# A change to a kernel

A Trainium2 kernel in Tile for eight cores. Each change is traced through the code before it is run; then its result is given, and at the end why.

## The inputs

From the reference program:

~~~python
kernel_name = 'mk_prb_d1_jaxref_r8_114a4e'
~~~

The reference program's inputs, by name, type and shape, before any split over the cores:

~~~text
L0_attn_x: bfloat16 [4, 512, 256]
L0_attn_wq: bfloat16 [256, 2048]
L0_attn_w_down: bfloat16 [256, 128]
L0_attn_w_up: bfloat16 [128, 4096]
L0_attn_wo: bfloat16 [2048, 256]
L0_ffn_gate_w: bfloat16 [8, 256]
L0_ffn_w1: bfloat16 [8, 256, 176]
L0_ffn_w2: bfloat16 [8, 176, 256]
L0_ffn_w3: bfloat16 [8, 256, 176]
L0_ffn_sw1: bfloat16 [256, 176]
L0_ffn_sw2: bfloat16 [176, 256]
L0_ffn_sw3: bfloat16 [256, 176]
~~~

## The kernel

This version passes the check below.

~~~python
import numpy as np
import ml_dtypes
import concourse.bass as bass
import concourse.tile as tile
from concourse import mybir
from concourse.masks import make_identity
from concourse.kernels.custom_comms.operand import get_peer_info
from concourse.libnrt import ArmIdentity
BF = mybir.dt.bfloat16
F32 = mybir.dt.float32
U32 = mybir.dt.uint32
ACTF = mybir.ActivationFunctionType
ALU = mybir.AluOpType
ET = mybir.EngineType
def input_shard_spec():
    return {
        "L0_attn_x": (("core_a", "core_b"), None, None),
        "L0_attn_wq": (None, "hbm"),
        "L0_attn_w_up": (None, "hbm"),
        "L0_attn_wo": ("hbm", None),
        "L0_ffn_w1": ("hbm", None, None),
        "L0_ffn_w3": ("hbm", None, None),
        "L0_ffn_w2": ("hbm", None, None),
        "L0_ffn_sw1": (None, "hbm"),
        "L0_ffn_sw3": (None, "hbm"),
        "L0_ffn_sw2": ("hbm", None),
    }
def rope_tables():
    inv = 1.0 / 10000.0 ** (np.arange(0, 128, 2, dtype=np.float32) / np.float32(128))
    ang = np.arange(512, dtype=np.float32)[:, None] * inv[None, :].astype(np.float32)
    cos = np.cos(ang).T
    sin = np.sin(ang).T
    cos = np.concatenate([cos, cos], 0).astype(ml_dtypes.bfloat16)
    sin = np.concatenate([sin, sin], 0).astype(ml_dtypes.bfloat16)
    return np.ascontiguousarray(np.stack([cos, sin], 1))
def kernel(tc, ins, outs):
    nc = tc.nc
    x = ins["L0_attn_x"]
    out = outs[0]
    pid = nc.vector.partition_id()
    cs_dram = nc.inline_tensor(rope_tables(), name="rope_cs")
    from contextlib import ExitStack
    with ExitStack() as st:
        cpool = st.enter_context(tc.sbuf_pool(name="const", bufs=1))
        wpool = st.enter_context(tc.sbuf_pool(name="weights", bufs=1))
        apool = st.enter_context(tc.sbuf_pool(name="acts", bufs=1))
        rpool = st.enter_context(tc.sbuf_pool(name="rope", bufs=2))
        ppool = st.enter_context(tc.sbuf_pool(name="probs", bufs=2))
        opool = st.enter_context(tc.sbuf_pool(name="onorm", bufs=3))
        psp = st.enter_context(tc.psum_pool(name="ps", bufs=8))
        def smt():
            return psp.tile([128, 512], F32, name="bank")
        x_sb = apool.tile([128, 4, 256], BF, name="x_sb")
        xv = x.rearrange("b (i p) d -> p (b i) d", p=128)
        nc.sync.dma_start(x_sb[:, 0:2, :], xv[:, 0:2, :])
        nc.scalar.dma_start(x_sb[:, 2:4, :], xv[:, 2:4, :])
        wd = wpool.tile([128, 2, 128], BF, name="wd")
        nc.sync.dma_start(wd[:], ins["L0_attn_w_down"].rearrange("(p k) c -> p k c", k=2))
        gw_sb = wpool.tile([8, 256], BF, name="gw_sb")
        nc.sync.dma_start(gw_sb[:], ins["L0_ffn_gate_w"][:, :])
        wup = wpool.tile([128, 8, 2, 128], BF, name="wup")
        nc.sync.dma_start(wup[:].rearrange("p h s c -> p (h s c)"), ins["L0_attn_w_up"][:, :])
        wq = wpool.tile([128, 2, 1024], BF, name="wq")
        nc.sync.dma_start(wq[:], ins["L0_attn_wq"].rearrange("(p k) c -> p k c", k=2))
        cs = wpool.tile([128, 2, 512], BF, name="cs")
        nc.sync.dma_start(cs[:], cs_dram[:, :, :])
        w1 = wpool.tile([128, 4, 2, 176], BF, name="w1")
        w3 = wpool.tile([128, 4, 2, 176], BF, name="w3")
        sw1 = wpool.tile([128, 2, 88], BF, name="sw1")
        sw3 = wpool.tile([128, 2, 88], BF, name="sw3")
        nc.sync.dma_start(w1[:], ins["L0_ffn_w1"].rearrange("e (p k) h -> p e k h", k=2))
        nc.sync.dma_start(w3[:], ins["L0_ffn_w3"].rearrange("e (p k) h -> p e k h", k=2))
        nc.sync.dma_start(sw1[:], ins["L0_ffn_sw1"].rearrange("(p k) h -> p k h", k=2))
        nc.sync.dma_start(sw3[:], ins["L0_ffn_sw3"].rearrange("(p k) h -> p k h", k=2))
        wo = wpool.tile([128, 8, 256], BF, name="wo")
        nc.sync.dma_start(wo[:], ins["L0_attn_wo"].rearrange("(h p) d -> p h d", p=128))
        w2 = wpool.tile([128, 7, 256], BF, name="w2")
        w2f = ins["L0_ffn_w2"].rearrange("e h d -> (e h) d")
        sw2 = ins["L0_ffn_sw2"]
        nc.sync.dma_start(w2[:, 0:5, :], w2f[0:640, :].rearrange("(j p) d -> p j d", p=128))
        nc.sync.dma_start(w2[0:64, 5, :], w2f[640:704, :])
        nc.sync.dma_start(w2[64:128, 5, :], sw2[0:64, :])
        nc.sync.dma_start(w2[0:24, 6, :], sw2[64:88, :])
        scr = cpool.tile([128, 2], F32, name="scr")
        nc.vector.memset(scr[:], 1.0)
        nc.scalar.activation(scr[:, 0:1], scr[:, 1:2], ACTF.Sqrt)
        ident = cpool.tile([128, 128], BF, name="ident")
        make_identity(nc, ident[:])
        warm = cpool.tile([128, 512], BF, name="warm")
        nc.gpsimd.memset(warm[:], 0.0)
        wps = smt()
        def warmup(n):
            for _ in range(n):
                nc.tensor.matmul(wps[:], lhsT=warm[:, 0:128], rhs=warm[:], start=True, stop=True)
        warmup(4)
        negm = cpool.tile([128, 896], F32, name="negm")
        nc.gpsimd.memset(negm[:], 0.0)
        nc.gpsimd.affine_select(negm[:], negm[:], pattern=[[-1, 896]], compare_op=ALU.is_ge, fill=-1e37, base=384, channel_multiplier=1)
        ones = cpool.tile([128, 128], BF, name="ones")
        nc.vector.memset(ones[:], 1.0)
        iota8 = cpool.tile([128, 8], F32, name="iota8")
        nc.gpsimd.iota(iota8[:], pattern=[[1, 8]], base=0, channel_multiplier=0, allow_small_or_imprecise_dtypes=True)
        iown = cpool.tile([128, 4], F32, name="iown")
        nc.vector.tensor_copy(iown[:], iota8[:, bass.ds((pid % 2) * 4, 4)])
        ckv1 = apool.tile([128, 4, 129], BF, name="ckv1")
        nc.vector.memset(ckv1[:, :, 128:129], 1.0)
        def tr_x(src, dst, eng):
            v = src[:].rearrange("p i (d k) -> p i k d", k=2)
            for h in range(2):
                ps = smt()
                pb = ps[:].bitcast(BF)[:, 0:512].rearrange("p (k t) -> p k t", k=2)
                for i in range(2):
                    for k in range(2):
                        nc.tensor.transpose(pb[:, k, i * 128 : (i + 1) * 128], v[:, 2 * h + i, k, :], ident[:])
                eng[h](dst[:, :, h * 256 : h * 256 + 256], pb)
        xT = apool.tile([128, 2, 512], BF, name="xT")
        tr_x(x_sb, xT, [nc.scalar.copy, nc.scalar.copy])
        warmup(4)
        stats = apool.tile([128, 4, 6], F32, name="stats")
        mv = apool.tile([128, 4, 2], F32, name="mv")
        for i in range(4):
            nc.vector.bn_stats(stats[:, i, :], x_sb[:, i, :])
            nc.vector.bn_aggr(mv[:, i, :], stats[:, i, :])
        vare = apool.tile([128, 4], F32, name="vare")
        nc.vector.tensor_scalar(vare[:], mv[:, :, 1], 1e-5, None, ALU.add)
        sd = apool.tile([128, 4], F32, name="sd")
        nc.scalar.activation(sd[:], vare[:], ACTF.Sqrt)
        rstd = apool.tile([128, 4], F32, name="rstd")
        nc.vector.reciprocal(rstd[:], sd[:])
        xn = apool.tile([128, 4, 256], BF, name="xn")
        for i in range(4):
            nc.vector.tensor_scalar(xn[:, i, :], x_sb[:, i, :], mv[:, i, 0:1], rstd[:, i : i + 1], ALU.subtract, ALU.mult)
        scr2 = cpool.tile([128, 1], F32, name="scr2")
        nc.scalar.activation(scr2[:], sd[:, 0:1], ACTF.Exp, scale=-1.0)
        xnT = apool.tile([128, 2, 512], BF, name="xnT")
        tr_x(xn, xnT, [nc.vector.tensor_copy, nc.vector.tensor_copy])
        gwT = apool.tile([128, 2, 8], BF, name="gwT")
        gps = smt()
        gpb = gps[:].bitcast(BF)[:, 0:16].rearrange("p (k e) -> p k e", k=2)
        gv = gw_sb[:].rearrange("e (d k) -> e k d", k=2)
        for k in range(2):
            nc.tensor.transpose(gpb[:, k, :], gv[:, k, :], ident[0:8, 0:8])
        nc.vector.tensor_copy(gwT[:], gpb)
        lps = smt()
        for k in range(2):
            nc.tensor.matmul(lps[:, 32:40], lhsT=ones[:], rhs=gwT[:, k, :], start=(k == 0), stop=(k == 1))
        for i in range(4):
            for k in range(2):
                nc.tensor.matmul(
                    lps[:, i * 8 : i * 8 + 8], lhsT=xT[:, k, i * 128 : (i + 1) * 128], rhs=gwT[:, k, :], start=(k == 0), stop=(k == 1)
                )
        mG = apool.tile([128, 4, 8], F32, name="mG")
        nc.vector.tensor_tensor(
            mG[:], lps[:, 32:40].unsqueeze(1).to_broadcast([128, 4, 8]), mv[:, :, 0:1].to_broadcast([128, 4, 8]), ALU.mult
        )
        lg = apool.tile([128, 4, 8], F32, name="lg")
        nc.vector.tensor_tensor(lg[:], lps[:, 0:32].rearrange("p (i e) -> p i e", e=8), mG[:], ALU.subtract)
        lg2 = apool.tile([128, 4, 8], F32, name="lg2")
        nc.vector.tensor_tensor(lg2[:], lg[:], rstd[:].unsqueeze(2).to_broadcast([128, 4, 8]), ALU.mult)
        eg = apool.tile([128, 4, 8], F32, name="eg")
        nc.scalar.activation(eg[:], lg2[:], ACTF.Exp, scale=-1.0)
        nc.vector.tensor_scalar(eg[:], eg[:], 1.0, None, ALU.add)
        sg = apool.tile([128, 4, 8], F32, name="sg")
        nc.vector.reciprocal(sg[:], eg[:])
        mx = apool.tile([128, 4, 8], F32, name="mx")
        mi = apool.tile([128, 4, 8], U32, name="mi")
        for i in range(4):
            nc.vector.max(mx[:, i, :], sg[:, i, :])
            nc.vector.max_index(mi[:, i, :], mx[:, i, :], sg[:, i, :])
        mif = apool.tile([128, 4, 2], F32, name="mif")
        nc.vector.tensor_copy(mif[:], mi[:, :, 0:2])
        den = apool.tile([128, 4], F32, name="den")
        nc.vector.scalar_tensor_tensor(den[:], mx[:, :, 0], 1e-20, mx[:, :, 1], ALU.add, ALU.add)
        rden = apool.tile([128, 4], F32, name="rden")
        nc.vector.reciprocal(rden[:], den[:])
        wts = apool.tile([128, 4, 2], F32, name="wts")
        nc.vector.scalar_tensor_tensor(
            wts[:], mx[:, :, 0:2], 1.25, rden[:].unsqueeze(2).to_broadcast([128, 4, 2]), ALU.mult, ALU.mult
        )
        eq = apool.tile([128, 4, 2, 4], F32, name="eq")
        nc.vector.tensor_tensor(
            eq[:], iown[:].unsqueeze(1).unsqueeze(1).to_broadcast([128, 4, 2, 4]), mif[:].unsqueeze(3).to_broadcast([128, 4, 2, 4]), ALU.is_equal
        )
        nc.vector.tensor_tensor(eq[:], eq[:], wts[:].unsqueeze(3).to_broadcast([128, 4, 2, 4]), ALU.mult)
        cown = apool.tile([128, 4, 4], F32, name="cown")
        nc.vector.tensor_tensor(cown[:], eq[:, :, 0, :], eq[:, :, 1, :], ALU.add)
        ckvT = apool.tile([128, 512], BF, name="ckvT")
        ps = smt()
        for k in range(2):
            nc.tensor.matmul(ps[:], lhsT=wd[:, k, :], rhs=xnT[:, k, :], start=(k == 0), stop=(k == 1))
        nc.scalar.copy(ckvT[:], ps[:])
        wk = wpool.tile([128, 4, 2, 2, 64], BF, name="wk")
        for s in range(2):
            nc.gpsimd.tensor_copy(wk[:, :, s], wup[:, :, 0, :].rearrange("p (g a) (c s) -> p g s a c", g=4, s=2)[:, :, s])
        wqv = wq[:].rearrange("p k (g c s) -> p k g s c", g=4, s=2)
        cos_b = cs[:, 0:1, :].to_broadcast([128, 2, 512])
        sin_b = cs[:, 1:2, :].to_broadcast([128, 2, 512])
        kr_all = apool.tile([128, 4, 2, 512], BF, name="kr_all")
        qr_all = apool.tile([128, 4, 2, 512], BF, name="qr_all")
        def rope(name, g, mm):
            raw = rpool.tile([128, 2, 512], BF, name=name + "raw", bufs=3)
            for h in range(2):
                ps = smt()
                mm(ps, h)
                nc.scalar.copy(raw[:, h, :], ps[:])
            A = rpool.tile([128, 2, 512], BF, name=name + "A")
            B = rpool.tile([128, 2, 512], BF, name=name + "B")
            nc.vector.tensor_tensor(A[:], raw[:], cos_b, ALU.mult)
            (nc.vector if g == 0 else nc.gpsimd).tensor_tensor(B[:], raw[:], sin_b, ALU.mult)
            rot = (kr_all if name == "k" else qr_all)[:, g]
            nc.vector.tensor_tensor(rot[:, 0, :], A[:, 0, :], B[:, 1, :], ALU.subtract)
            nc.vector.tensor_tensor(rot[:, 1, :], A[:, 1, :], B[:, 0, :], ALU.add)
            return rot
        def kproj(g):
            def mm(ps, h):
                nc.tensor.matmul(ps[:], lhsT=wk[:, g, h].rearrange("p a c -> p (a c)"), rhs=ckvT[:], start=True, stop=True)
            return rope("k", g, mm)
        def qproj(g):
            def mm(ps, h):
                for k in range(2):
                    nc.tensor.matmul(ps[:], lhsT=wqv[:, k, g, h, :], rhs=xnT[:, k, :], start=(k == 0), stop=(k == 1))
            return rope("q", g, mm)
        kr = [None] * 4
        qr = [None] * 4
        def proj(g):
            kr[g] = kproj(g)
            qr[g] = qproj(g)
        proj(0)
        ps = smt()
        for i in range(4):
            for k in range(2):
                nc.tensor.matmul(
                    ps[:, i * 128 : (i + 1) * 128], lhsT=xnT[:, k, i * 128 : (i + 1) * 128], rhs=wd[:, k, :], start=(k == 0), stop=(k == 1)
                )
        nc.scalar.copy(ckv1[:, :, 0:128], ps[:].rearrange("p (i c) -> p i c", c=128))
        gt = apool.tile([128, 4, 792], BF, name="gt")
        def moe_up(i, c):
            segs = (0, 1) if c == 0 else (2, 3)
            ts = slice(i * 128, (i + 1) * 128)
            hu = []
            for wt, swt in ((w1, sw1), (w3, sw3)):
                ps = smt()
                hu.append(ps)
                for k in range(2):
                    nc.tensor.matmul(
                        ps[:, 0:352].rearrange("p (e h) -> p e h", e=2),
                        lhsT=xnT[:, k, ts],
                        rhs=wt[:, segs[0] : segs[0] + 2, k, :],
                        start=(k == 0),
                        stop=(k == 1),
                    )
                if c == 1:
                    for k in range(2):
                        nc.tensor.matmul(ps[:, 352:440], lhsT=xnT[:, k, ts], rhs=swt[:, k, :], start=(k == 0), stop=(k == 1))
            hps, ups = hu
            width = 352 if c == 0 else 440
            th = opool.tile([128, 440], F32, name="th", bufs=2)
            nc.scalar.activation(th[:, 0:width], hps[:, 0:width], ACTF.Tanh, scale=0.5)
            sl = opool.tile([128, 440], BF, name="sl")
            nc.vector.scalar_tensor_tensor(sl[:, 0:width], th[:, 0:width], 1.0, hps[:, 0:width], ALU.add, ALU.mult)
            for n, e in enumerate(segs):
                nc.vector.scalar_tensor_tensor(
                    gt[:, i, e * 176 : e * 176 + 176],
                    ups[:, n * 176 : n * 176 + 176],
                    cown[:, i, e : e + 1],
                    sl[:, n * 176 : n * 176 + 176],
                    ALU.mult,
                    ALU.mult,
                )
            if c == 1:
                nc.vector.scalar_tensor_tensor(gt[:, i, 704:792], ups[:, 352:440], 0.5, sl[:, 352:440], ALU.mult, ALU.mult)
        gT = apool.tile([128, 7, 512], BF, name="gT")
        def gtr(m):
            w = 24 if m == 6 else 128
            ps = smt()
            pb = ps[:].bitcast(BF)[:, 0:512]
            for i in range(4):
                nc.tensor.transpose(pb[0:w, i * 128 : (i + 1) * 128], gt[:, i, m * 128 : m * 128 + w], ident[:])
            (nc.scalar.copy if m % 2 else nc.vector.tensor_copy)(gT[0:w, m, :], pb[0:w, :])
        wvT = wpool.tile([128, 8, 128], BF, name="wvT")
        wvo = wpool.tile([128, 8, 256], BF, name="wvo")
        def wvo_tr():
            ps = smt()
            pb = ps[:].bitcast(BF).rearrange("p (h l) -> p h l", h=8)
            for h in range(8):
                nc.tensor.transpose(pb[:, h, :], wup[:, h, 1, :], ident[:])
            nc.vector.tensor_copy(wvT[:], pb)
        def wvo_mm(g):
            ps = smt()
            pv = ps[:].rearrange("p (b d) -> p b d", d=256)
            for h in range(2):
                nc.tensor.matmul(pv[:, h, :], lhsT=wvT[:, g * 2 + h, :], rhs=wo[:, g * 2 + h, :], start=True, stop=True)
            nc.scalar.copy(wvo[:, g * 2 : g * 2 + 2, :], pv)
        oT = apool.tile([128, 8, 512], BF, name="oT")
        ri_all = apool.tile([128, 4, 4, 2], F32, name="ri_all")
        SCALE = 128.0 ** -0.5
        pts = [None] * 4
        POFF = [0, 512, 1024, 896]
        def scores(g):
            pt = ppool.tile([128, 2, 1280], BF, name="pt")
            pts[g] = pt
            for js in ((0,), (1, 3), (2,)):
                scs = [smt(), smt()]
                o0 = POFF[js[0]]
                n = 0
                for j in js:
                    w = 512 - 128 * j
                    for s in range(2):
                        for a in range(2):
                            pr = slice(a * 64, a * 64 + 64)
                            nc.tensor.matmul(
                                scs[a][:, n : n + w],
                                lhsT=kr[g][pr, s, j * 128 : (j + 1) * 128],
                                rhs=qr[g][pr, s, j * 128 : 512],
                                start=(s == 0),
                                stop=(s == 1),
                            )
                    n += w
                for a in range(2):
                    nc.scalar.activation(pt[:, a, o0 : o0 + n], scs[a][:, 0:n], ACTF.Exp, scale=SCALE)
                for j in js:
                    dg = pt[:, :, POFF[j] : POFF[j] + 128]
                    nc.gpsimd.affine_select(dg, dg, pattern=[[0, 2], [1, 128]], compare_op=ALU.is_ge, fill=0.0, base=0, channel_multiplier=-1)
        def attv(g, i):
            pt = pts[g]
            av = smt()
            for a in range(2):
                for j in range(i + 1):
                    c0 = POFF[j] + (i - j) * 128
                    nc.tensor.matmul(
                        av[:, a * 129 : a * 129 + 129],
                        lhsT=pt[:, a, c0 : c0 + 128],
                        rhs=ckv1[:, j, :],
                        start=(j == 0),
                        stop=(j == i),
                    )
            avv = av[:, 0:258].rearrange("p (a c) -> p a c", c=129)
            ri = ri_all[:, g, i, :]
            nc.vector.reciprocal(ri, avv[:, :, 128])
            on = opool.tile([128, 2, 128], BF, name="on")
            nc.vector.tensor_tensor(on[:], avv[:, :, 0:128], ri.unsqueeze(2).to_broadcast([128, 2, 128]), ALU.mult)
            ab = av[:].bitcast(BF)[:, 768:1024].rearrange("p (a t) -> p a t", a=2)
            for a in range(2):
                nc.tensor.transpose(ab[:, a, :], on[:, a, :], ident[:])
            nc.scalar.copy(oT[:, 2 * g : 2 * g + 2, i * 128 : (i + 1) * 128], ab)
        base = apool.tile([128, 4, 256], F32, name="base")
        part = apool.tile([128, 4, 256], BF, name="part")
        pos = [None] * 4
        def out_a(i):
            po = smt()
            pos[i] = po
            ts = slice(i * 128, (i + 1) * 128)
            for m in range(7):
                w = 24 if m == 6 else 128
                nc.tensor.matmul(po[:, 0:256], lhsT=gT[0:w, m, ts], rhs=w2[0:w, m, :], start=(m == 0), stop=(m == 6))
        def out_base(i):
            nc.vector.scalar_tensor_tensor(base[:, i, :], x_sb[:, i, :], 0.5, pos[i][:, 0:256], ALU.mult, ALU.add)
        def out_b(i):
            po = smt()
            ts = slice(i * 128, (i + 1) * 128)
            for h in range(8):
                nc.tensor.matmul(po[:, 0:256], lhsT=oT[:, h, ts], rhs=wvo[:, h, :], start=(h == 0), stop=(h == 7))
            nc.vector.tensor_tensor(part[:, i, :], base[:, i, :], po[:, 0:256], ALU.add)
        def safe_attention():
            with tc.For_i(0, 4) as g:
                with tc.For_i(0, 4) as i:
                    ql = opool.tile([128, 2, 128], BF, name="ql")
                    nc.vector.tensor_copy(ql[:], qr_all[:, bass.ds(g, 1), :, bass.ds(i * 128, 128)].rearrange("p o s t -> p (o s) t"))
                    kl = opool.tile([128, 2, 512], BF, name="kl")
                    nc.vector.tensor_copy(kl[:], kr_all[:, bass.ds(g, 1), :, :].rearrange("p o s t -> p (o s) t"))
                    for a in range(2):
                        pr = slice(a * 64, a * 64 + 64)
                        sc = smt()
                        for s in range(2):
                            nc.tensor.matmul(
                                sc[:],
                                lhsT=ql[pr, s, :],
                                rhs=kl[pr, s, :],
                                start=(s == 0),
                                stop=(s == 1),
                            )
                        sf = rpool.tile([128, 512], F32, name="sf")
                        nc.vector.tensor_tensor(sf[:], sc[:], negm[:, bass.ds(384 - i * 128, 512)], ALU.add)
                        nm = opool.tile([128, 1], F32, name="nm")
                        nc.vector.reduce_max(nm[:], sf[:], axis=mybir.AxisListType.X)
                        nc.vector.tensor_scalar(nm[:], nm[:], -SCALE, None, ALU.mult)
                        pf = opool.tile([128, 512], BF, name="pf")
                        nc.scalar.activation(pf[:], sf[:], ACTF.Exp, bias=nm[:], scale=SCALE)
                        tp = smt()
                        tb = tp[:].bitcast(BF)
                        for j in range(4):
                            nc.tensor.transpose(tb[:, j * 128 : (j + 1) * 128], pf[:, j * 128 : (j + 1) * 128], ident[:])
                        pT = opool.tile([128, 512], BF, name="pT")
                        nc.vector.tensor_copy(pT[:], tb[:, 0:512])
                        av = smt()
                        for j in range(4):
                            nc.tensor.matmul(
                                av[:, 0:129], lhsT=pT[:, j * 128 : (j + 1) * 128], rhs=ckv1[:, j, :], start=(j == 0), stop=(j == 3)
                            )
                        rs = opool.tile([128, 1], F32, name="rs")
                        nc.vector.reciprocal(rs[:], av[:, 128:129])
                        o1 = opool.tile([128, 128], BF, name="o1")
                        nc.vector.tensor_scalar(o1[:], av[:, 0:128], rs[:], None, ALU.mult)
                        ot = smt()
                        ob = ot[:].bitcast(BF)[:, 0:128]
                        nc.tensor.transpose(ob, o1[:], ident[:])
                        nc.vector.tensor_copy(oT[:, bass.ds(g * 2 + a, 1), bass.ds(i * 128, 128)].rearrange("p o t -> p (o t)"), ob)
        moe_up(0, 0)
        moe_up(0, 1)
        proj(1)
        scores(0)
        moe_up(1, 0)
        moe_up(1, 1)
        proj(2)
        wvo_tr()
        scores(1)
        for i in range(4):
            attv(0, i)
        moe_up(2, 0)
        moe_up(2, 1)
        proj(3)
        for p in range(4):
            wvo_mm(p)
        scores(2)
        for i in range(4):
            attv(1, i)
        moe_up(3, 0)
        moe_up(3, 1)
        scores(3)
        for i in range(4):
            gtr(i)
            attv(2, i)
        for i in range(4):
            attv(3, i)
        rif = ri_all[:].rearrange("p a b c -> p (a b c)")
        rcl = apool.tile([128, 32], F32, name="rcl")
        nc.vector.tensor_scalar(rcl[:], rif, 1e-25, 1e25, ALU.max, ALU.min)
        bad = apool.tile([128, 32], BF, name="bad")
        nc.vector.tensor_tensor(bad[:], rcl[:], rif, ALU.not_equal)
        bps = smt()
        nc.tensor.matmul(bps[0:1, 0:32], lhsT=ones[:, 0:1], rhs=bad[:], start=True, stop=True)
        flag = apool.tile([1, 1], mybir.dt.int32, name="flag")
        nc.vector.reduce_max(flag[:], bps[0:1, 0:32], axis=mybir.AxisListType.X)
        for m in range(4, 7):
            gtr(m)
        for i in range(4):
            out_a(i)
        unsafe = nc.values_load(flag[0:1, 0:1], min_val=0, max_val=128)
        with tc.If(unsafe > 0):
            safe_attention()
        for i in range(4):
            out_base(i)
        for i in range(4):
            out_b(i)
        recv = apool.tile([128, 8, 1024], BF, name="recv")
        fin = apool.tile([128, 4, 4, 256], BF, name="fin")
        outv = out.rearrange("b (i p) d -> p i b d", p=128)
        with tc.collective(replica_groups=[list(range(8))], shared_outs=[recv[:]], sems=4) as cc:
            sems = cc.sems
            by_logical = {ArmIdentity(k, n=128).logical: ArmIdentity(k, n=128) for k in range(128)}
            for arm in tc.SwitchCoreId([ET.Pool, ET.DVE, ET.SP], n=128):
                r = arm.logical % 8
                home = arm.logical - r
                if r == 0:
                    total = 0
                    for q in range(1, 8):
                        total += get_peer_info(by_logical[home + q].pa, arm.pa).peer_dma_mask.bit_count()
                    cc.wait_entry_barrier(synchronizes=[recv[:]])
                    rv = recv[:].rearrange("p (b s) c -> p s b c", s=2)
                    for i in range(4):
                        cs_ = slice(i * 256, i * 256 + 256)
                        cc.wait_inc(sems[i], total, acquire=[recv[:, :, cs_]])
                        nc.vector.tensor_tensor(fin[:, i, 0, :], part[:, i, :], recv[:, 1, cs_], ALU.add)
                        nc.vector.tensor_tensor(fin[:, i, 1:4, :], rv[:, 0, 1:4, cs_], rv[:, 1, 1:4, cs_], ALU.add)
                        nc.sync.dma_start(outv[:, i], fin[:, i])
                else:
                    to = get_peer_info(arm.pa, by_logical[home].pa)
                    for i in range(4):
                        cc.remote_dma(
                            recv[:, r, i * 256 : i * 256 + 256],
                            part[:, i, :],
                            remote_sem=sems[i],
                            pid=to.peer_pid,
                            routing_id=to.peer_routing_id,
                            dma_engine_mask=to.peer_dma_mask,
                        )
~~~

## The check

Each version is built for the chip and then run in the instruction-level simulator with its race detector on. The run must end, and the outputs must be finite and agree with the reference within bounds. A version can fail by a data race, a semaphore race, a deadlock, NaN or inf, wrong values, a read of memory that it has not written, or a refusal by the build. The simulator fills memory that was never written with NaN and refuses most reads of bytes that still belong to an earlier tile. Tile gives a tile its slot at its first write; tiles of one tag take their slots in the order in which the code first writes them, while other ready work may be reordered; a deadlock over slots is found when the kernel is built. The race detector takes semaphore waits and drains, with what follows from them, as order. Queue order serves between TensorE's matmuls and transposes, except in the row-tile case below; on another engine it does not order a compute instruction's write after an earlier compute instruction's read, whatever the distance. It also counts as data races, when nothing orders them, two engines on one PSUM bank and 32-partition quadrant, reads included; two matmuls from different row tiles of one tiling mode into one bank and quadrant; and two Pool instructions in which different Q7 cores both read or both write the same 16 partitions, the cores being counted from each operand's start partition. A wait on an engine's compute instruction covers its earlier compute instructions. Most reads of SBUF or PSUM bytes last written under another tensor's name are refused, padding included.

## Change 1, to the kernel above

~~~diff
--- before.py
+++ after.py
@@ -276,7 +276,7 @@
             pb = ps[:].bitcast(BF)[:, 0:512]
             for i in range(4):
                 nc.tensor.transpose(pb[0:w, i * 128 : (i + 1) * 128], gt[:, i, m * 128 : m * 128 + w], ident[:])
-            (nc.scalar.copy if m % 2 else nc.vector.tensor_copy)(gT[0:w, m, :], pb[0:w, :])
+            (nc.scalar.copy if m % 2 or m > 3 else nc.vector.tensor_copy)(gT[0:w, m, :], pb[0:w, :])
         wvT = wpool.tile([128, 8, 128], BF, name="wvT")
         wvo = wpool.tile([128, 8, 256], BF, name="wvo")
         def wvo_tr():
@@ -445,13 +445,14 @@
             gtr(m)
         for i in range(4):
             out_a(i)
-        unsafe = nc.values_load(flag[0:1, 0:1], min_val=0, max_val=128)
-        with tc.If(unsafe > 0):
-            safe_attention()
-        for i in range(4):
-            out_base(i)
-        for i in range(4):
-            out_b(i)
+        with tc.manual_schedule(engines={ET.DVE}):
+            unsafe = nc.values_load(flag[0:1, 0:1], min_val=0, max_val=128)
+            with tc.If(unsafe > 0):
+                safe_attention()
+            for i in range(4):
+                out_base(i)
+            for i in range(4):
+                out_b(i)
         recv = apool.tile([128, 8, 1024], BF, name="recv")
         fin = apool.tile([128, 4, 4, 256], BF, name="fin")
         outv = out.rearrange("b (i p) d -> p i b d", p=128)
~~~

### Trace

1. The diff, hunk by hunk.
 - Hunk 1: in `gtr(m)` the evacuation engine becomes `nc.scalar.copy if m % 2 or m > 3 else nc.vector.tensor_copy`. It touches the PSUM tag `bank` (8 slots) as a source and `gT[0:w, m, :]` as a destination.
 - Hunk 2: `values_load`, the `If` with `safe_attention()`, `out_base` and `out_b` move inside `with tc.manual_schedule(engines={ET.DVE}):`. It touches `flag`, `base`, `part`, `oT`, the four `pos` banks and four further `po` banks. No shape, semaphore count or tag changes.

2. Hunk 1, by value of m. m=0: vector; 1: scalar; 2: vector; 3: scalar, all as before. m=4: `4 % 2` is 0 but `4 > 3`, so scalar, formerly vector. m=5: scalar as before. m=6: scalar, formerly vector. Two copies change engine, so the last three are all on ScalarE.

3. Is the moved copy legal? The source is `ps[:].bitcast(BF)[:, 0:512]`, 1024 bytes in one bank, sliced to 128 partitions for m=4 and 24 for m=6. The destination is bf16 SBUF. The Trainium skill's PSUM page says that ScalarE may read PSUM at any dtype from an element-aligned address; its 4-byte limit concerns writes into PSUM, and this write goes to SBUF. Both operands start at partition 0. Legal.

4. Does m=6 expose unwritten bytes? The transposes write `pb[0:24, ...]` from `gt[:, i, 768:792]`; 768+24 = 792 is the exact width of `gt`. The copy reads `pb[0:24, :]`, and `out_a` reads `gT[0:24, 6, ts]`. Partitions 24 to 127 of block 6 are never written and never read. The engine change leaves these ranges alone.

5. Is the order around the moved copies still held? `gT` is a Tile tile: ScalarE's writes are followed by the matmuls `lhsT=gT[0:w, m, ts]`, and the dependency comes from the tile's accesses whichever engine writes. The bank is read by one engine only, after four transposes, and its release depends on that reader. Blocks m=4 and m=6 are disjoint columns of `gT`. No PSUM bank of these copies is read by two engines. Values: both copies are bf16 to bf16, so nothing is rounded.

6. Hunk 2, names. `ET` is bound to `mybir.EngineType`, and `ET.DVE` is already used in `SwitchCoreId`. `pos[i]` is filled by `out_a(i)` before the block; `unsafe` is assigned and used inside it; `part` is read later by the collective. The indentation closes no tile pool, since `apool`, `opool`, `rpool` and `psp` belong to the outer `ExitStack`.

7. What does the block fix? Its body is not printed; its name and argument suggest that DVE instructions inside it keep code order while other engines stay with the scheduler. On that reading DVE runs its load of `flag`, the branch, `out_base` 0..3, then the four additions of `out_b`. Whether the builder accepts an `If` holding two `For_i` loops inside the block cannot be read here.

8. Does the fixed DVE order contradict data flow? The producer of `flag` is `nc.vector.reduce_max(flag[:], bps[0:1, 0:32], ...)`, earlier in code and outside. `out_base(0)` needs `pos[0]`, which needs the seven matmuls of `out_a(0)`; these need `gT` 0..6. Of those, m=0 and 2 come from DVE copies earlier in the code, and m=4..6 now from ScalarE. So no DVE instruction placed before the block is needed late by it, and none inside waits for a later DVE instruction. `out_b(i)` additions need `base` (written earlier in the same order) and `po`, which needs `oT` and `wvo`. No cycle on DVE.

9. Slots: can the pinned order deadlock `bank`? First writes near the end run: `bps`, gtr 4, 5, 6, then `pos` 0, 1, 2, 3, which makes eight tiles. When the branch is reached in code order, `pos` 0..3 hold four slots until `out_base`, and `out_base` now certainly follows the `If`. The other four are freed by `reduce_max` (for `bps`) and by the three ScalarE copies (for gtr 4..6). These copies are needed by `out_a`, whose tiles are first written before any tile of the `If`.

10. Inside the branch, does the body fit four slots? Trip a=0 takes `sc`, `tp`, `av`, `ot`: four tiles. `sc` ends at the `sf` addition, `tp` at the `pT` copy, `av` at the `o1` scaling, `ot` at the `oT` copy. Trip a=1 takes four more, its `sc` taking the slot that the first `sc` released. A middle iteration, g=1 i=2, is the same body, as is the last, g=3 i=3. At most four are needed and each is freed by DVE instructions that stand earlier than the next need. The DVE code order of the loop body is also its data order: `ql`, `kl`, `sf`, `nm`, `pT`, `rs`, `o1`, `oT`.

11. After the branch: `out_base(0..3)` in order free the four `pos` slots. `out_b(0)`'s `po` takes a free slot, and the fourth `po` still has one, since four are free even before `out_base`. TensorE can fill these while DVE does `base`; the DVE adds then follow. A DVE order of base 0, 1, 2, 3, part 0, 1, 2, 3 blocks nothing: no `out_b` slot must be released before a `base` can run.

12. Does moving order onto DVE remove a wait? Among the hazards are `base[:, i, :]` write then read on DVE, `oT` written by DVE in the branch and by ScalarE in `attv` then read by TensorE, and `part` read by the remote DMA. The VectorE page warns that its DRAIN does not make a same-engine read-after-write safe, so the base-to-part pair needs a real wait. `base(0)` and `part(0)` have three `base` instructions between them, and `base(3)` and `part(3)` have three `part` ones. Queue distance alone is not proof, but Tile's notes give it tracking of dependencies and all semaphores; the printed call names engine scheduling, with no request to drop synchronization as a `tile_critical` might. The unseen body leaves this as residual doubt.

13. Values on both paths. If the flag is 0, `oT` holds the `attv` results; otherwise the loops overwrite all eight heads and four blocks. `base` is still `0.5*x + po` and `part` is `base + po`. Four additions per core are unchanged, so the sums sent to `recv` are unchanged.

14. The collective is untouched: `sems[i]` still counts `total` bits of the seven peers' masks, with `part` written earlier.

15. Weighing. The riskiest new arrangement is the block pinning `out_base` behind the branch while `pos` holds four banks. It closes with the three `gT` copies and `reduce_max`, which free the other four banks before the branch's first `sc`. Hunk 1 is legal and neutral in value. What remains is the unprinted behaviour of `manual_schedule` around control flow: a refusal or ordering cycle at build is the leading alternative. The forecast is a pass.

Verdict before the run: it passes the check (chance of passing: 74 in 100).

### Result

The version deadlocked.

~~~text
concourse.bass_interp.DeadlockException: Deadlock detected!
Tile bank_1009 (needed by I-980, BassTileConditionalBlock from kernel.py::450) is waiting for a slot of tag 'bank' (without tag= or offset=, a tile's tag is its name) of pool 'ps' (bufs=8); only 4 of that tag's slots are held (by bank_932, bank_940, bank_948, bank_956), but this control-flow block can't start until as many are free as its body uses.
If the tiles on a line above must be live at the same time, raise bufs= for their tag or give some of them another tag.
Core 0, ins I-1067, InstTensorScalarPtr from kernel.py::357 deadlocked waiting for instruction I-980, BassTileConditionalBlock from kernel.py::450 to start in instruction I-1067
Core 0, ins I-1068, InstTensorScalarPtr from kernel.py::357 deadlocked waiting for instruction I-1067, InstTensorScalarPtr from kernel.py::357 to start in instruction I-1068
Core 0, ins I-1069, InstTensorScalarPtr from kernel.py::357 deadlocked waiting for instruction I-1068, InstTensorScalarPtr from kernel.py::357 to start in instruction I-1069
Core 0, ins I-1072, InstMatmult from kernel.py::362 deadlocked waiting for instruction I-1037, InstTensorCopy from kernel.py::407 to complete in instruction I-1072
Core 0, ins I-1072, InstMatmult from kernel.py::362 deadlocked waiting for instruction I-1065, InstMatmult from kernel.py::406 to start in instruction I-1072
Core 0, ins I-1073, InstMatmult from kernel.py::362 deadlocked waiting for instruction I-1037, InstTensorCopy from kernel.py::407 to complete in instruction I-1073
Core 0, ins I-1073, InstMatmult from kernel.py::362 deadlocked waiting for instruction I-1072, InstMatmult from kernel.py::362 to start in instruction I-1073
Core 0, ins I-1073, InstMatmult from kernels/tile_own_4886828fad0
~~~

## Trying a fix

The conditional block I-980 waits for `bank` slots: 8 exist, 4 are held by bank_932, 940, 948 and 956, and 4 free slots do not suffice. A block needs slots for its body's tiles, at most `bufs` of a tag, before it starts; `safe_attention` names `sc`, `tp`, `av`, `ot` for each of two `a`, so likely 8, not the 4 of step 10. The holders are likely `pos` 0..3, whose last readers are the `out_base` instructions. The message has the first, I-1067, waiting for I-980 to start, and I-1068 and I-1069 behind it. `manual_schedule` for DVE pinned that order and closed the cycle; the text is cut after I-1073. A repair must put all four `out_base` before the branch in the pinned order. They need nothing from it, while `out_b` needs `oT` and must stay behind.

~~~diff
--- before.py
+++ after.py
@@ -447,9 +447,9 @@
             out_a(i)
         with tc.manual_schedule(engines={ET.DVE}):
+            for i in range(4):
+                out_base(i)
             unsafe = nc.values_load(flag[0:1, 0:1], min_val=0, max_val=128)
             with tc.If(unsafe > 0):
                 safe_attention()
-            for i in range(4):
-                out_base(i)
             for i in range(4):
                 out_b(i)
~~~

The four `out_base` now free the `pos` slots before I-980, `reduce_max` frees `bps`, and ScalarE frees the three `gtr` banks, so all 8 slots can be free for the branch. `base` reads only `x_sb` and `pos`, neither written in the branch, so values stay the same. `out_b` takes four slots afterwards. The remaining risk is a second fault behind the deadlock, such as the pinned block meeting the loops or the collective. A pass is likely. Chance of passing: 88 in 100.

The patched version passed the check.

The run confirms that DVE order with `out_base` first removes the slot cycle; it does not test hunk 1 alone or how many slots the block reserves, and the patched version was not run on a chip. The patch cures the fault for the check. It gives up `out_base` behind the branch, so DVE's load of `flag` now follows those four. "A repair must put all four" is too strong: fewer `bank` tiles in `safe_attention` is another place to mend.

## Why change 1 failed

The deciding rule is the message's own: the block "can't start until as many are free as its body uses". `for a in range(2)` is a Python loop, so its `smt()` calls are traced twice, while the two `For_i` loops trace their body once. Before the change nothing tied `out_base` to the branch on DVE, and the scheduler was free to run it first, which emptied the `pos` banks.

On a chip. The build stops while the instructions are being ordered, so no program exists and nothing reaches a chip.

The trace in hindsight. Step 10 went wrong. It said "At most four are needed and each is freed by DVE instructions that stand earlier than the next need", treating the body as if its tiles took slots one at a time from outside. That a block may start on a partial supply was assumed, not checked. Tile schedules an `If` as a discrete unit, so nothing outside, `out_base` included, can free a slot halfway; and by the message's rule the block can't start until as many are free as its body uses.

Steps 9 and 11 had the other half right: `pos` holds four slots and `out_base` certainly follows the `If`. Step 8's "No cycle on DVE" holds only for data flow, which is what that step asked; it left out slots, and through `bank` the `If` depends on `out_base`. Step 15 then closed the riskiest place with four free slots, which is the number that fails. The patched version keeps the pinning and changes only what stands ahead of the branch, which was enough; the doubt in step 7 about an `If` with loops inside the block did not come true.

To carry over. When a change pins instructions behind a Tile `If`, count the slots of each tag still held by tiles that only those instructions release, and compare the remainder with the tiles of that tag that the block's body writes, Python loops unrolled and at most `bufs`, as the safe bound; a hand-counted peak of live tiles may be too low.
